# A change to a kernel

A Trainium2 kernel in raw Bass. Each change is traced through the code before it is run; then its result is given, and at the end why.

## The inputs

From the reference program:

~~~python
kernel_name = 'mk_conv_preact_d2_conv_nchw384_r2_e15f68'
~~~

The reference program's inputs, by name, type and shape:

~~~text
x: float32 [16, 192, 32, 32]
L0_conv_in_proj_w: float32 [844, 192]
L0_conv_conv_w: float32 [448, 1, 3, 3]
L0_conv_conv_b: float32 [448]
L0_conv_dt_bias: float32 [12]
L0_conv_A_log: float32 [12]
L0_conv_D: float32 [12]
L0_conv_norm_w: float32 [384]
L0_conv_norm_b: float32 [384]
L0_conv_out_proj_w: float32 [192, 384]
L1_conv_W_proj: float32 [416, 192]
L1_conv_b_proj: float32 [416]
L1_conv_A_log: float32 [192, 16]
L1_conv_D: float32 [192]
L1_conv_dt_bias: float32 [192]
L1_conv_W_out: float32 [192, 192]
L1_conv_b_out: float32 [192]
~~~

## The kernel

This version passes the check below. Parts that the changes do not touch are left out, as marked.

~~~python
from contextlib import ExitStack
import concourse.bass as bass
from concourse import mybir
ALU = mybir.AluOpType
ACT = mybir.ActivationFunctionType
F32 = mybir.dt.float32
BF16 = mybir.dt.bfloat16
AX_X = mybir.AxisListType.X
P = 128
B, C, H, W = 16, 192, 32, 32
L = H * W
Q = 128
NCH = L // Q
CB_ = C - P
GROUP = 6
GEPS = 1e-5
LEPS = 1e-5
DI = 384
NS = 32
NH = 12
HD = 32
XM = DI // P
CONVD = DI + 2 * NS
PROJ0 = 2 * DI + 2 * NS + NH
BC0, DT0 = 2 * DI, 2 * DI + 2 * NS
HPB = 4
NRB = NH // HPB
MASKED = -1e30
S1 = 16
PROJ1 = 2 * C + 2 * S1
BLK = 32
SG = P // BLK
NG = S1 // SG
NB = C // BLK
WB = P // BLK
HALF = L // 2
CPH = HALF // Q
HU = NG * NB
UNITS = 2 * HU
SLOTS = UNITS
FILLS = 8
FILL_AT = (0, 0, 1, 1, 1, 1, 2, 2)
FILL_COPY_AT = (0, 0, 1, 1, 2, 2, 3, 3)
CONV_ORDER = (0, 3, 1, 2)
CONV_AT = (3, 5, 7, 10)
IM_AT = (2, 3, 4, 7)
IM_FILLS = (2, 6, 4, 8)
CONV_BANKS = ((6, 7), (4, 5), (6, 7), (4, 5))
BC_CONV = 1
PW = W + 1
TAPW = 6
IML = (H + 2) * PW + 1
IMB = (H // 2 + 2) * PW + 1
STAGE = IML + 2
BSTAGE = IMB + 2
SSD_AT = 13
SSD_LAST = 9
PRE_AT = SSD_AT + 2 * (NCH - 1) + SSD_LAST
P1_AT = (4, 5, 6, 7)
EARLY_AT = 41
END_AT = (38, 10)
END_STEPS = 4
COL_DB, COL_D, COL_BC = C, 2 * P, 2 * C
WCOLS = 2 * C + 2 * S1
PIECE = (0, 2)
MID = 1
P1_PIECES = ("dA", "BC", "xA", "xdB")
P1_TILES = [(what, h) for what in P1_PIECES for h in range(2)]
BIAS = {"dA": 0, "xdB": 1, "xA": 2, "BC": 3}
K_D2, K_BC, K_XA, K_X2, K_MID = 2, 3, 5, 6, 8
K_ALL = len(P1_TILES)
BC_STORE_AT, MID_STORE_AT, LAST_STORE_AT = 5, 6, 8
OUT_AT = 19
SLOTS_DU, DRING, WRING, HRING, CRING = 4, 3, 2, 3, 6
LEAD = 3
BATCH = 2
BATCHES = UNITS // BATCH
HALF_BATCHES = HU // BATCH
WIDE = NG * WB
WIDE_BATCHES = WIDE // BATCH
def unit(i):
    p = i % HU
    if p < WIDE:
        return p // WB, p % WB
    return (p - WIDE) // (NB - WB), WB + (p - WIDE) % (NB - WB)
def last_of_group(i0, g):
    return i0 + WIDE + (NB - WB) * (g + 1) - 1
def block_load(i):
    return i // HU * NB + unit(i)[1]
FRONT_UNITS = 9
def decay_bank(i):
    if i < FRONT_UNITS:
        return (0, 1, None)[i % 3]
    if i >= 38:
        return i % 2
    return 6 + i % 2 if 31 <= i < 36 else None
DECAY_HOME = [(8 if i < FRONT_UNITS else i % DRING + 8) if decay_bank(i) is None else decay_bank(i) for i in range(UNITS)]
DECAY_BEFORE = [max((j for j in range(i - UNITS, i) if DECAY_HOME[j % UNITS] == DECAY_HOME[i])) for i in range(UNITS)]
LOADS = 2 * NB
FIRST_USE = [min(i for i in range(UNITS) if block_load(i) == j) for j in range(LOADS)]
LAST_USE = [max(i for i in range(UNITS) if block_load(i) == j) for j in range(LOADS)]
class Signal:
    def __init__(self, sem, per_image):
        self.sem, self.per_image = sem, per_image
    def at(self, n, k):
        return n * self.per_image + k
class Steps:
    def __init__(self, eng, raised, n):
        self.eng, self.raised, self.n, self.done = eng, raised, n, 0
    def __call__(self, ins):
        self.done += 1
        ins.then_inc(self.raised.sem, 1)
        self.eng.wait_ge(self.raised.sem, self.raised.at(self.n, self.done))
def build(nc, scratch, x_d, inw_d, cw_d, cb_d, dtb_d, alog0_d, d0_d, nw_d, nb_d, outw_d,
          wp_d, bp_d, alog1_d, d1_d, dtb1_d, wo_d, bo_d, out_d):
    with ExitStack() as ctx:
        def sb(name, shape, dt=F32):
            return ctx.enter_context(nc.sbuf_tensor(name, shape, dt))
        def sem(name):
            return ctx.enter_context(nc.semaphore(name))
        def sig(name, per_image):
            return Signal(sem(name), per_image)
        bank = [ctx.enter_context(nc.psum_tensor(f"bank{i}", [P, 512], F32)) for i in range(8)]
        B_GATE, B_OUT, B_YSUM = 0, 1, 2
        B_XY, B_CBT, B_STATE = 3, 4, 5
        B_LAST = ((6, 7), (0, 1))
        FILL_BANKS = (3, 4, 5)
        B_CSUM, B_DT = 3, 5
        ROW_BANKS = (6, 6, 7)
# ... lines 130 to 152 left out
        dtb = sb("dtb", [P, 1])
        dtt = sb("dtt", [P, HALF])
# ... lines 155 to 199 left out
        at = [0]
        def part(n):
            at[0] += n
            return ssd[:, at[0] - n:at[0]]
# ... lines 204 to 219 left out
        def decay_of(i):
            return dec[:, DECAY_HOME[i] - 8, :] if DECAY_HOME[i] >= 8 else bank[DECAY_HOME[i]][:, :]
# ... lines 222 to 224 left out
        bc_d = nc.dram_tensor("bc_rows", (2, S1, 2, HALF), F32, kind="Internal").ap()
        hst = sb("hst", [P, HRING, HALF])
        carry = sb("carry", [P, HU])
# ... lines 228 to 249 left out
        fill_ps = sig("fill_ps", FILLS)
        fill_copied = sig("fill_copied", FILLS)
        dtt_ready = sig("dtt_ready", 2)
# ... lines 253 to 307 left out
        scanned = sig("scanned", UNITS)
        carried = sig("carried", HU)
# ... lines 310 to 312 left out
        x1_ps = sig("x1_ps", 4)
# ... lines 314 to 322 left out
        def bc(ap, shape):
            return ap.to_broadcast(shape)
        def chunk_at(s, stage):
            c, odd = divmod(s - SSD_AT - stage, 2)
            return c if not odd and 0 <= c < NCH else -1
        def passes(eng, run):
            run(-1, 1, False, False, True, True)
            run(0, 0, True, False, True, True)
            with eng.Fori(0, (B - 4) // 2) as i:
                run(2 * i + 1, 1, True, True, True, True)
                run(2 * i + 2, 0, True, True, True, True)
            run(B - 3, 1, True, True, True, True)
            run(B - 2, 0, True, True, True, False)
            run(B - 1, 1, True, True, False, False)
            run(B, 0, False, True, False, False)
# ... lines 338 to 378 left out
        def _(sp):
            n = [0]
            def load(dst, src):
                sp.dma_start(dst, src, allow_slow_non_contiguous=True).then_inc(s_wload, 16)
                n[0] += 1
            def load_x(k):
                sp.dma_start(xa[:, :], x_d[k, 0:P, :]).then_inc(x_loaded.sem, 16)
                for h in range(2):
                    sp.dma_start(xb[h * CB_:(h + 1) * CB_, :], x_d[k, P:C, h * HALF:(h + 1) * HALF]).then_inc(x_loaded.sem, 16)
# ... lines 388 to 421 left out
            def column(dst, src):
                load(dst, src.rearrange("(p a) -> p a", a=1))
# ... lines 424 to 433 left out
            def keep(par, which, src, piece, done):
                if piece == MID:
                    for h in range(2):
                        sp.dma_start(kept[par, h, P:C, which, :],
                                     src[h * CB_:(h + 1) * CB_, MID, :]).then_inc(done.sem, 16)
                else:
                    h = piece // 2
                    sp.dma_start(kept[par, h, 0:P, which, :], src[:, piece, :]).then_inc(done.sem, 16)
            def keep_rows(h):
                for w in range(2):
                    sp.dma_start(bc_d[h, :, w, :], bcm[w * S1:(w + 1) * S1, h, :]).then_inc(kept_bc.sem, 16)
            def read_block(j, par):
                hf, k = divmod(j, NB)
                src = kept[par, hf, k * BLK:(k + 1) * BLK, :, :].rearrange("d k t -> d (k t)").unsqueeze(1)
                dst = durep[:, j % SLOTS_DU, :, :].rearrange("p k t -> p (k t)")
                sp.dma_start(dst, bc(src, [BLK, SG, 2 * HALF])).then_inc(du_read[j % SLOTS_DU].sem, 16)
            def read_rows(hf, g):
                src = bc_d[hf, SG * g:SG * (g + 1), :, :].rearrange("n w t -> n (w t)").unsqueeze(0)
                dst = bcrep[:, g, :, :].rearrange("p w t -> p (w t)")
                sp.dma_start(dst, bc(src, [BLK, SG, 2 * HALF])).then_inc(bc_read[g].sem, 16)
            def reads(b, s, par, prev):
# ... lines 455 to 460 left out
                if s == 1:
                    if prev:
                        sp.wait_ge(scanned.sem, scanned.at(b - 1, LAST_USE[LOADS - 2] + 1))
                    read_block(2, par)
                    read_rows(0, 1)
                if s == 2:
                    if prev:
                        sp.wait_ge(scanned.sem, scanned.at(b - 1, LAST_USE[LOADS - 1] + 1))
                    read_block(3, par)
                    if prev:
                        sp.wait_ge(hc_ready.sem, hc_ready.at(b - 1, last_of_group(HU, 2) + 1))
                    read_rows(0, 2)
                if s == 3:
                    if prev:
                        sp.wait_ge(hc_ready.sem, hc_ready.at(b - 1, last_of_group(HU, 3) + 1))
                    read_rows(0, 3)
                for j in range(SLOTS_DU, LOADS):
                    free = LAST_USE[j - SLOTS_DU]
                    if s == free + LEAD:
                        sp.wait_ge(scanned.sem, scanned.at(b, free + 1))
                        read_block(j, par)
                for g in range(NG):
# ... lines 483 to 500 left out
            def traffic(b, par, scan, end, first, load_next):
# ... lines 502 to 526 left out
                if first:
                    sp.wait_ge(u1_first.sem, u1_first.at(b + 1, 1))
                    keep(1 - par, 1, u1, 0, kept_first)
                    if scan:
                        sp.wait_ge(hc_ready.sem, hc_ready.at(b, last_of_group(HU, 0) + 1))
                    keep(1 - par, 0, delta, 0, kept_first)
                    sp.wait_ge(p1_copied.sem, p1_copied.at(b + 1, K_BC))
# ... lines 534 to 545 left out
        def _(pool):
            done = [0]
            def made_before(ins):
                done[0] += 1
                ins.then_inc(s_pool, 1)
                pool.wait_ge(s_pool, done[0])
# ... lines 552 to 554 left out
            made_before(nc.gpsimd.memset(dtt[:, :], 0.0))
            nc.gpsimd.memset(boc[:, :], 0.0).then_inc(s_const, 1)
            pool.wait_ge(s_const, 1)
            for t in (ident, identb, maskneg):
# ... lines 559 to 576 left out
            for t, off in ((ga[:, :], 0), (gb[0:CB_, :], P)):
# ... lines 578 to 580 left out
                made_before(nc.gpsimd.affine_select(out=v, in_=v, compare_op=ALU.is_ge, fill=0.0,
                                                    base=GROUP - 1 - off,
                                                    pattern=[[GROUP, 43], [0, GROUP]], channel_multiplier=-1))
            nc.gpsimd.memset(carry[:, :], 0.0).then_inc(s_const, 1)
            pool.wait_ge(s_const, 2)
            pool.wait_ge(s_prep, PREPS)
            def group_rstd(n, g):
                pool.wait_ge(gve_ready.sem, gve_ready.at(n, g + 1))
                nc.gpsimd.tensor_tensor(gr[:, :], gv[:, :], neghalf[:, :], ALU.pow).then_inc(grstd_ready.sem, 1)
            def scaled_x(n, c):
                pool.wait_ge(xt_copied.sem, xt_copied.at(n, c + 1))
                if c == 0:
                    pool.wait_ge(wend_ready.sem, wend_ready.at(n, 1))
                if c >= 2:
                    pool.wait_ge(state_ps.sem, state_ps.at(n, c - 1))
                nc.gpsimd.tensor_tensor(xw[:, c % 2, :].rearrange("p (h d) -> p h d", d=HD),
                                        xtok[:, c % 2, 0:DI].rearrange("p (h d) -> p h d", d=HD),
                                        bc(wend[:, c, :].unsqueeze(2), [P, NH, HD]), ALU.mult).then_inc(xw_ready.sem, 1)
            def layer_rstd(n, c):
                pool.wait_ge(lve_ready.sem, lve_ready.at(n, c + 1))
                k = slice(c % 2, c % 2 + 1)
                nc.gpsimd.tensor_tensor(lrs[:, k], lve[:, k], neghalf[:, 0:1], ALU.pow).then_inc(lrs_ready.sem, 1)
                pool.wait_ge(lrs_ready.sem, lrs_ready.at(n, c + 1))
                nc.gpsimd.tensor_tensor(lmr[:, k], lnm[:, k], lrs[:, k], ALU.mult).then_inc(lmr_ready.sem, 1)
            def first_block(n, s):
                c = chunk_at(s, 5)
                if c >= 0:
                    layer_rstd(n, c)
                c = chunk_at(s, 1)
                if c >= 0:
                    if c < NCH - 1:
                        scaled_x(n, c)
                if s == PRE_AT + 3:
                    group_rstd(n, 1)
            def second_half(n, s, par):
                for piece in (MID, 2):
                    if s == piece + 1:
                        pool.wait_ge(delta_ready.sem, delta_ready.at(n, piece + 1))
                        pool.wait_ge(p1_copied.sem, p1_copied.at(n, (K_MID, K_X2)[piece - 1]))
                        nc.gpsimd.tensor_tensor(u1[:, piece, :], delta[:, piece, :], xcm[:, piece, :], ALU.mult).then_inc(u1_later.sem, 1)
            def states_by_c(n, i, prev):
                hf, (g, k) = i // HU, unit(i)
                pool.wait_ge(scanned.sem, scanned.at(n, i + 1))
                if k == 0:
                    pool.wait_ge(bc_read[g].sem, bc_read[g].at(n, 16 * (hf + 1)))
                if i == last_of_group(0, 0):
                    pool.wait_ge(kept_bc.sem, kept_bc.at(n, 16 * 4))
                if i >= CRING or prev:
                    pool.wait_ge(y_sum_ps.sem, y_sum_ps.at(n, (i - CRING) // BATCH + 1))
                nc.gpsimd.tensor_tensor(hc[:, i % CRING, :], hst[:, i % HRING, :], bcrep[:, g, 1, :],
                                        ALU.mult).then_inc(hc_ready.sem, 1)
            def run(b, par, scan, end, first, more):
                for s in range(SLOTS if scan or first else 2):
                    if s < 2:
                        if end:
                            states_by_c(b - 1, UNITS - 2 + s, False)
                    elif scan:
                        states_by_c(b, s - 2, end)
                    if scan:
                        second_half(b, s, par)
                    if first:
                        first_block(b + 1, s)
                    if more and s == EARLY_AT + 4:
                        group_rstd(b + 2, 0)
            group_rstd(0, 0)
            passes(pool, run)
        @block.scalar
        def _(act):
            nc.scalar.preload_act_table_set(EXP_LN)
            act.wait_ge(s_const, 2)
            for j, (_, n, kn, outs) in enumerate(jobs):
                act.wait_ge(s_wps, j + 1)
                for dst, s, w in outs:
                    src = bank[j % 8][0:kn, s:s + w]
                    nc.scalar.copy(dst, src).then_inc(s_wev, 1)
            act.wait_ge(s_wload, 16 * NLOADS)
            nc.scalar.activation(aneg0[:, :], aneg0[:, :], ACT.Exp).then_inc(s_wev, 1)
            nc.scalar.activation(aneg1[:, :], aneg1[:, :], ACT.Exp).then_inc(s_wev, 1)
            nc.scalar.copy(ga[:, P + CB_:2 * P], ga[:, P:P + CB_]).then_inc(s_wev, 1)
            nc.scalar.copy(gb[0:CB_, P + CB_:2 * P], gb[0:CB_, P:P + CB_]).then_inc(s_wev, 1)
            act.wait_ge(s_wev, copies[-1] + 4)
            nc.scalar.copy(gb[CB_:P, 0:2 * P], gb[0:CB_, 0:2 * P]).then_inc(s_wev, 1)
            act.wait_ge(s_prep, PREPS)
            def staged(t, r0):
                return t[:, r0 * PW + 1:r0 * PW + 1 + 16 * PW].rearrange("p (r w) -> p r w", w=PW)[:, :, 0:W]
            def copy_conv(n, u):
                m = CONV_ORDER[u]
# ... lines 668 to 683 left out
            def copy_fill(n, k):
                ps = bank[FILL_BANKS[k % 3]]
                act.wait_ge(fill_ps.sem, fill_ps.at(n, k + 1))
                m, h = FILL_TILES[k]
                by_row = ps[:, :].rearrange("p (r w) -> p r w", w=W)
                if m == XM:
# ... lines 690 to 692 left out
                    r, other = 17 * PW + 1, bank[FILL_BANKS[(k - 1) % 3]]
                    nc.scalar.copy(bcst[1][0:2 * NS, 1:W + 1], other[0:2 * NS, HALF - W:HALF]).then_inc(fill_copied.sem, 1)
                    ins = nc.scalar.copy(bcst[0][0:2 * NS, r:r + W], ps[0:2 * NS, 0:W])
                else:
# ... lines 697 to 700 left out
            def exp_rows(n, c, r):
                act.wait_ge(row_ps.sem, row_ps.at(n, NRB * c + r + 1))
                if r == 0 and c == 0:
                    act.wait_ge(ncs_ready.sem, ncs_ready.at(n, 1))
                if r == 0 and c >= 2:
                    act.wait_ge(y_ps.sem, y_ps.at(n, c - 1))
                for k in range(HPB):
                    h = HPB * r + k
                    ins = nc.scalar.activation(att[:, c % 2, h, :], bank[ROW_BANKS[r]][:, k * Q:(k + 1) * Q], ACT.Exp,
                                               bias=ncs[:, c, h:h + 1])
                ins.then_inc(row_exp.sem, 1)
            def first_block(n, s, step, par, last, again):
# ... lines 713 to 751 left out
                if c >= 0:
                    exp_rows(n, c, 0)
                    act.wait_ge(xt_ps.sem, xt_ps.at(n, c + 1))
                    if c >= 2:
                        act.wait_ge(xw_ready.sem, xw_ready.at(n, c - 1))
                        act.wait_ge(state_ps.sem, state_ps.at(n, c - 1))
                    nc.scalar.copy(xtok[:, c % 2, :], bank[B_XY][:, :]).then_inc(xt_copied.sem, 1)
                c = chunk_at(s, 5)
                if c >= 0:
# ... lines 761 to 786 left out
            def softplus_parts(n, h, step):
                cc = slice(h, h + 1)
                act.wait_ge(p1_copied.sem, p1_copied.at(n, (1, K_MID, K_D2)[h]))
                act.wait_ge(y_ps.sem, y_ps.at(n, NCH))
                step(nc.scalar.activation(sp_e[:, cc, :], delta[:, cc, :], ACT.Abs))
                nc.scalar.activation(sp_e[:, cc, :], sp_e[:, cc, :], ACT.Exp, scale=-1.0).then_inc(spe_ready.sem, 1)
                act.wait_ge(spe_ready.sem, spe_ready.at(n, h + 1))
                nc.scalar.activation(sp_l[:, cc, :], sp_e[:, cc, :], ACT.Ln, bias=1.0).then_inc(spl_ready.sem, 1)
            def second_half(n, s, par, step):
                if s == 0:
                    softplus_parts(n, MID, step)
                if s == 1:
                    softplus_parts(n, 2, step)
            def decay(n, i, prev, first):
                (g, k), j = unit(i), block_load(i)
                if i == FIRST_USE[j]:
                    read = du_read[j % SLOTS_DU]
                    act.wait_ge(read.sem, read.at(n, 16 * (j // SLOTS_DU + 1)))
                free = DECAY_BEFORE[i]
                if free >= 0 or prev:
                    act.wait_ge(scanned.sem, scanned.at(n, free + 1))
                if first and i == 31:
                    act.wait_ge(row_exp.sem, row_exp.at(n + 1, NRB * NCH))
                if first and i == 38:
                    act.wait_ge(gated.sem, gated.at(n + 1, NCH))
                if first and i == 39:
                    act.wait_ge(x1_ready.sem, x1_ready.at(n + 1, 2 * NCH))
                nc.scalar.activation(decay_of(i), durep[:, j % SLOTS_DU, 0, :], ACT.Exp,
                                     scale=aneg1[:, g * NB + k:g * NB + k + 1]).then_inc(decay_ready.sem, 1)
            def keep_carry(n, i):
                act.wait_ge(scanned.sem, scanned.at(n, i + 1))
                nc.scalar.copy(carry[:, i:i + 1], hst[:, i % HRING, HALF - 1:HALF]).then_inc(carried.sem, 1)
            def copy_wide(n, hf):
                act.wait_ge(y_sum_ps.sem, y_sum_ps.at(n, HALF_BATCHES * hf + WIDE_BATCHES))
                nc.scalar.copy(y1a[:, :], bank[B_YSUM][:, :]).then_inc(y1_copied.sem, 1)
            def copy_rest(n, hf):
                r = slice(hf * CB_, (hf + 1) * CB_)
                act.wait_ge(y_sum_ps.sem, y_sum_ps.at(n, HALF_BATCHES * (hf + 1)))
                nc.scalar.copy(y1b[r, :], bank[B_YSUM][r, :]).then_inc(y1_copied.sem, 1)
            def finish(n, s, h, par):
                j = s - END_AT[h]
                t = slice(h * HALF, (h + 1) * HALF)
                if j == 1:
                    act.wait_ge(o1_ps.sem, o1_ps.at(n, 2 * h + 1))
                    nc.scalar.activation(x1a[par][:, t], bank[B_LAST[h][0]][:, :], ACT.Identity,
                                         bias=boc[:, 0:1]).then_inc(out_ready.sem, 1)
                if j == 3:
                    act.wait_ge(o1_ps.sem, o1_ps.at(n, 2 * h + 2))
                    r = slice(h * CB_, (h + 1) * CB_)
                    nc.scalar.activation(x1b[par][r, :], bank[B_LAST[h][1]][r, :], ACT.Identity,
                                         bias=boc[r, 1:2]).then_inc(out_ready.sem, 1)
            def run(b, par, scan, end, first, more):
                step = Steps(act, act_steps, b + 1)
                mid_step = Steps(act, act_mid_steps, b)
                for s in range(SLOTS if scan or first else END_AT[1] + END_STEPS):
                    if scan:
                        for i in (0, 1) if s == 0 else (s + 1,) if s + 1 < UNITS else ():
                            decay(b, i, end, first)
                        if 2 <= s < HU + 2:
                            keep_carry(b, s - 2)
                    if scan:
                        second_half(b, s, par, mid_step)
                    if first:
                        first_block(b + 1, s, step, 1 - par, scan, end)
                    if scan:
                        for hf in range(2):
                            if s == hf * HU + BATCH * WIDE_BATCHES + 2:
                                copy_wide(b, hf)
                        if s == HU + 2:
                            copy_rest(b, 0)
                    if end:
                        if s == 2:
                            copy_rest(b - 1, 1)
                        finish(b - 1, s, 1, 1 - par)
                    if scan:
                        finish(b, s, 0, par)
                assert not first or step.done == ACT_STEPS, step.done
            passes(act, run)
        @block.vector
        def _(dve):
            dve.wait_ge(s_const, 2)
            nc.vector.tensor_reduce(sel[:, :], ident[:, :].rearrange("p (c n) -> p c n", n=SG), AX_X, ALU.add).then_inc(s_prep, 1)
            nc.vector.tensor_reduce(eye, ident[:, :].rearrange("p (g c) -> p c g", c=BLK), AX_X, ALU.add).then_inc(s_prep, 1)
            dve.wait_ge(s_wload, 16 * NLOADS)
            dve.wait_ge(s_prep, 2)
# ... lines 872 to 880 left out
            dve.wait_ge(s_wev, copies[-1] + 5)
            nc.vector.tensor_scalar(gb[:, 0:2 * P], gb[:, 0:2 * P], 0.5, None, ALU.mult).then_inc(s_prep, 1)
            nc.vector.tensor_tensor(p1b[:, 0:2], p1b[:, 0:2], p1b[:, 4:6], ALU.add).then_inc(s_prep, 1)
            nc.vector.tensor_scalar(diag1a[:, :], ident[:, :], d1c[:, 0:1], None, ALU.mult).then_inc(s_prep, 1)
            nc.vector.tensor_scalar(diag1b[:, :], ident[:, :], d1c[:, 1:2], None, ALU.mult).then_inc(s_prep, 1)
            nc.vector.tensor_scalar(aneg0[:, :], aneg0[:, :], -1.0, None, ALU.mult).then_inc(s_prep, 1)
            nc.vector.tensor_scalar(aneg1[:, :], aneg1[:, :], -1.0, None, ALU.mult).then_inc(s_prep, 1)
            dve.wait_ge(s_prep, PREPS)
            def channel_stats(t, k, h):
                return nc.vector.bn_stats(st[:, k, h, :], t[:, h * HALF:(h + 1) * HALF])
            def channel_moments():
                nc.vector.memset(spare[:, :], 0.0)
                nc.vector.bn_aggr(mv[:, 0, :], st[:, 0, :, :].rearrange("p a s -> p (a s)")).then_inc(stats_ready.sem, 1)
                nc.vector.bn_aggr(mv[:, 1, :], st[:, 1, 0, :]).then_inc(stats_ready.sem, 1)
            def group_deviation(n, g, step):
                dve.wait_ge(gmean_ps.sem, gmean_ps.at(n, g + 1))
                step(nc.vector.tensor_scalar(gm[:, :], bank[4 - g][:, 0:2], 1.0 / GROUP, None, ALU.mult))
                step(nc.vector.tensor_tensor(gd[:, :], mv[:, :, 0], gm[:, :], ALU.subtract))
                step(nc.vector.tensor_tensor(gd[:, :], gd[:, :], gd[:, :], ALU.mult))
                nc.vector.tensor_tensor(gq[:, :], gd[:, :], mv[:, :, 1], ALU.add).then_inc(gdev_ready.sem, 1)
            def group_variance(n, g):
                dve.wait_ge(gvar_ps.sem, gvar_ps.at(n, g + 1))
                nc.vector.tensor_scalar(gv[:, :], bank[4][:, 2:4], 1.0 / GROUP, GEPS, ALU.mult, ALU.add).then_inc(gve_ready.sem, 1)
            def normalise_groups(n, g, ta, tb):
                dve.wait_ge(grstd_ready.sem, grstd_ready.at(n, g + 1))
                nc.vector.tensor_scalar(xna[:, :], ta, gm[:, 0:1], gr[:, 0:1], ALU.subtract, ALU.mult).then_inc(xn_ready.sem, 1)
                nc.vector.tensor_scalar(xnb[:, :], tb, gm[:, 1:2], gr[:, 1:2], ALU.subtract, ALU.mult).then_inc(xn_ready.sem, 1)
            def softplus(v, e, l, u, out, step):
                step(nc.vector.tensor_scalar(u, e, 1.0, None, ALU.add))
                step(nc.vector.scalar_tensor_tensor(u, u, -1.0, e, ALU.add, ALU.subtract))
                step(nc.vector.tensor_tensor(u, l, u, ALU.subtract))
                return nc.vector.scalar_tensor_tensor(out, v, 0.0, u, ALU.max, ALU.add)
            def carry_state(n, c, step):
                sv = state[0:NS, :].rearrange("p (h d) -> p h d", d=HD)
                dve.wait_ge(state_ps.sem, state_ps.at(n, c + 1))
                if c == 0:
                    nc.vector.tensor_copy(state[0:NS, :], bank[B_STATE][0:NS, 0:DI]).then_inc(state_ready.sem, 1)
                    return
                step(nc.vector.tensor_tensor(sv, sv, bc(cexp[0:NS, 1, c, :].unsqueeze(2), [NS, NH, HD]), ALU.mult))
                nc.vector.tensor_tensor(state[0:NS, :], state[0:NS, :], bank[B_STATE][0:NS, 0:DI], ALU.add).then_inc(state_ready.sem, 1)
            def from_state(n, c):
                dve.wait_ge(inter_ps.sem, inter_ps.at(n, c))
                nc.vector.tensor_tensor(yint[:, c % 2, :].rearrange("p (h d) -> p h d", d=HD),
                                        bank[B_STATE][:, 0:DI].rearrange("p (h d) -> p h d", d=HD),
                                        bc(cexp[:, 0, c, :].unsqueeze(2), [P, NH, HD]), ALU.mult).then_inc(yint_ready.sem, 1)
            def plus_dx(n, c):
                dve.wait_ge(y_ps.sem, y_ps.at(n, c + 1))
                for m in range(XM):
                    ins = nc.vector.scalar_tensor_tensor(ydx[:, m, :], xs[m][:, c * Q:(c + 1) * Q], dcol[:, m:m + 1],
                                                         bank[B_XY][:, m * Q:(m + 1) * Q], ALU.mult, ALU.add)
                ins.then_inc(ydx_ready.sem, 1)
            def chunk_output(n, c, step):
# ... lines 933 to 937 left out
                else:
                    dve.wait_ge(yint_ready.sem, yint_ready.at(n, c))
                    ins = nc.vector.tensor_tensor(y0[:, c % 2, :], yint[:, c % 2, :], bank[B_XY][:, 0:DI], ALU.add)
                ins.then_inc(y0_ready.sem, 1)
                dve.wait_ge(y0_ready.sem, y0_ready.at(n, c + 1))
                step(nc.vector.bn_stats(lst[:, c % 2, :], y0[:, c % 2, :]))
                nc.vector.memset(spare[:, :], 0.0)
                step(nc.vector.bn_aggr(lmv[:, c % 2, :], lst[:, c % 2, :]))
                nc.vector.tensor_scalar(lnm[:, c % 2:c % 2 + 1], lmv[:, c % 2, 0:1], -1.0, None, ALU.mult)
                nc.vector.tensor_scalar(lve[:, c % 2:c % 2 + 1], lmv[:, c % 2, 1:2], LEPS, None, ALU.add).then_inc(lve_ready.sem, 1)
            def attention(n, c):
                dve.wait_ge(row_exp.sem, row_exp.at(n, NRB * (c + 1)))
                dve.wait_ge(cb_ps.sem, cb_ps.at(n, c + 1))
                a = att[:, c % 2, :, :]
                nc.vector.tensor_tensor(a, a, bc(bank[B_CBT][:, 0:Q].unsqueeze(1), [P, NH, Q]), ALU.mult).then_inc(att_ready.sem, 1)
            def gate(n, c):
                dve.wait_ge(yt_made.sem, yt_made.at(n, c + 1))
                dve.wait_ge(z_ps.sem, z_ps.at(n, c + 1))
                yz = yzt[:, c % 2, :, :].rearrange("p m q -> p (m q)")
                nc.vector.tensor_tensor(yz, yz, bank[B_GATE][:, 0:DI], ALU.mult).then_inc(gated.sem, 1)
            def residual(n, c, par):
                dve.wait_ge(o0_ps.sem, o0_ps.at(n, c + 1))
                t = slice(c * Q, (c + 1) * Q)
                nc.vector.tensor_tensor(x1a[par][:, t], bank[B_OUT][:, 0:Q], xa[:, t], ALU.add).then_inc(x1_ready.sem, 1)
                r, t = slice(c // CPH * CB_, (c // CPH + 1) * CB_), slice(c % CPH * Q, (c % CPH + 1) * Q)
                nc.vector.tensor_tensor(x1b[par][r, t], bank[B_OUT][r, Q:2 * Q], xb[r, t], ALU.add).then_inc(x1_ready.sem, 1)
            def first_block_soon(n, s, step, par, last, again):
                if s == 0:
                    if last:
                        dve.wait_ge(p1_ps.sem, p1_ps.at(n - 1, K_ALL))
                    normalise_groups(n, 0, xa[:, :], xb[:, :])
                if s == 2:
                    dve.wait_ge(fill_ps.sem, fill_ps.at(n, 6))
                    for h in range(2):
                        nc.vector.tensor_scalar(dtt[(1 - h) * CB_:(1 - h) * CB_ + NH, :], bank[FILL_BANKS[(4 + h) % 3]][2 * NS:2 * NS + NH, :],
                                                dtb[2 * NS:2 * NS + NH, :], None, ALU.add).then_inc(dtt_ready.sem, 1)
                if s == 5:
                    dve.wait_ge(dtl_ready.sem, dtl_ready.at(n, 1))
                    step(softplus(dtx[:, :, :], dte[:, :, :], dtl[:, :, :], dtu[:, :, :], dt0[:, :, :], step))
                    nc.vector.tensor_tensor(da0[:, :, :], dt0[:, :, :], bc(aneg0[:, :].unsqueeze(1), [P, NCH, NH]),
                                            ALU.mult).then_inc(da_ready.sem, 1)
                if s == 6:
                    step(nc.vector.tensor_scalar(lndt[:, :, :], dt0[:, :, :], TINY, None, ALU.max))
                    dve.wait_ge(cs_ps.sem, cs_ps.at(n, 1))
                    step(nc.vector.tensor_copy(csum[:, :, :, :].rearrange("p a c h -> p (a c h)"),
                                               bank[B_CSUM][:, 0:2 * NCH * NH]))
                    nc.vector.tensor_tensor(wend[:, :, :], csum[:, 1, :, :], csum[:, 0, :, :], ALU.subtract).then_inc(csum_ready.sem, 1)
                if s == 8:
                    dve.wait_ge(lndt_ready.sem, lndt_ready.at(n, 1))
                    nc.vector.tensor_tensor(ncs[:, :, :], lndt[:, :, :], csum[:, 0, :, :], ALU.subtract).then_inc(ncs_ready.sem, 1)
                    dve.wait_ge(wexp_ready.sem, wexp_ready.at(n, 1))
                    nc.vector.tensor_tensor(wend[:, :, :], wend[:, :, :], dt0[:, :, :], ALU.mult).then_inc(wend_ready.sem, 1)
                c = chunk_at(s, 3)
                if 0 <= c < NCH - 1:
# ... lines 992 to 996 left out
                if c >= 0:
                    plus_dx(n, c)
                c = chunk_at(s, 2)
                if c >= 1:
                    from_state(n, c)
                if s == PRE_AT + 2:
                    group_deviation(n, 1, step)
                if s == PRE_AT + 3:
                    group_variance(n, 1)
                if s == PRE_AT + 4:
                    normalise_groups(n, 1, x1a[par][:, :], x1b[par][:, :])
            def loaded_stats(n, step):
                dve.wait_ge(x_loaded.sem, x_loaded.at(n, 48))
                for h in range(2):
                    channel_stats(xa, 0, h)
                step(channel_stats(xb, 1, 0))
                channel_moments()
            def first_block_later(n, s, step, par, again):
                c = chunk_at(s, 2)
                if c >= 0:
                    attention(n, c)
                c = chunk_at(s, 4)
                if c >= 0:
                    chunk_output(n, c, step)
                c = chunk_at(s, SSD_LAST)
                if c >= 0:
                    if c == 0 and again:
                        dve.wait_ge(stored.sem, stored.at(n - 2, 48))
                    residual(n, c, par)
                if c in (CPH - 1, NCH - 1):
                    h = c // CPH
                    dve.wait_ge(x1_ready.sem, x1_ready.at(n, 2 * (c + 1)))
                    channel_stats(x1a[par], 0, h)
                    if h:
                        step(channel_stats(x1b[par], 1, 0))
                        channel_moments()
                if s == PRE_AT + 6:
                    softplus_piece(n, 0, step)
                if s == PRE_AT + 7:
                    dve.wait_ge(delta_ready.sem, delta_ready.at(n, 1))
                    dve.wait_ge(p1_copied.sem, p1_copied.at(n, K_XA))
                    nc.vector.tensor_tensor(u1[:, 0, :], delta[:, 0, :], xcm[:, 0, :], ALU.mult).then_inc(u1_first.sem, 1)
            def softplus_piece(n, h, step):
                cc = slice(h, h + 1)
                dve.wait_ge(spl_ready.sem, spl_ready.at(n, h + 1))
                d = delta[:, cc, :]
                softplus(d, sp_e[:, cc, :], sp_l[:, cc, :], u1[:, cc, :], d, step).then_inc(delta_ready.sem, 1)
            def inputs(n, i, prev):
                hf, (g, k), j = i // HU, unit(i), block_load(i)
                if i == FIRST_USE[j]:
                    read = du_read[j % SLOTS_DU]
# ... lines 1048 to 1053 left out
                if i >= WRING or prev:
                    dve.wait_ge(scanned.sem, scanned.at(n, i - WRING + 1))
                nc.vector.tensor_tensor(wr[:, i % WRING, :], durep[:, j % SLOTS_DU, 1, :], bcrep[:, g, 0, :],
                                        ALU.mult).then_inc(w_made.sem, 1)
            def scan_unit(n, i, prev):
                hf, g = i // HU, i % HU
                dve.wait_ge(decay_ready.sem, decay_ready.at(n, i + 1))
                dve.wait_ge(w_made.sem, w_made.at(n, i + 1))
                if i >= HRING or prev:
                    dve.wait_ge(hc_ready.sem, hc_ready.at(n, i - HRING + 1))
                    if HRING <= i < HU + HRING:
                        dve.wait_ge(carried.sem, carried.at(n, i - HRING + 1))
                if hf:
                    dve.wait_ge(carried.sem, carried.at(n, g + 1))
                nc.vector.tensor_tensor_scan(hst[:, i % HRING, :], decay_of(i), wr[:, i % WRING, :],
                                             carry[:, g:g + 1] if hf else 0.0, ALU.mult, ALU.add).then_inc(scanned.sem, 1)
            early = Steps(dve, dve_early_steps, 0)
            loaded_stats(0, early)
            group_deviation(0, 0, early)
            group_variance(0, 0)
            def run(b, par, scan, end, first, more):
                step = Steps(dve, dve_steps, b + 1)
                early = Steps(dve, dve_early_steps, b + 2)
                mid_step = Steps(dve, dve_mid_steps, b)
                for s in range(SLOTS if scan or first else END_AT[1] + END_STEPS):
                    if first:
                        first_block_soon(b + 1, s, step, 1 - par, scan, end)
                    if s == 0:
                        if end:
                            scan_unit(b - 1, UNITS - 1, False)
                    elif scan:
                        scan_unit(b, s - 1, end)
                    if scan:
                        inputs(b, s, end)
                        for piece in (MID, 2):
                            if s == piece:
                                softplus_piece(b, piece, mid_step)
                    if first:
                        first_block_later(b + 1, s, step, 1 - par, end)
                    if more and s == EARLY_AT:
                        loaded_stats(b + 2, early)
                    if more and s == EARLY_AT + 2:
                        group_deviation(b + 2, 0, early)
                    if more and s == EARLY_AT + 3:
                        group_variance(b + 2, 0)
                assert not first or step.done == DVE_STEPS, step.done
            passes(dve, run)
        @block.tensor
        def _(pe):
# ... lines 1103 to 1110 left out
            def mm(out, lhsT, rhs, start, stop):
                return nc.tensor.matmul(out, lhsT, rhs, start=start, stop=stop, skip_group_check=True)
            def group_sum(out, stats):
                for m in range(2):
                    mm(out[:, m:m + 1], ga[:, m * P:(m + 1) * P], stats[0], True, False)
                    ins = mm(out[:, m:m + 1], gb[:, m * P:(m + 1) * P], stats[1], False, True)
                return ins
            def group_means(n, g):
                pe.wait_ge(stats_ready.sem, stats_ready.at(n, 2 * g + 2))
                group_sum(bank[4 - g][:, 0:2], (mv[:, 0, 0:1], mv[:, 1, 0:1])).then_inc(gmean_ps.sem, 1)
            def group_variances(n, g):
                pe.wait_ge(gdev_ready.sem, gdev_ready.at(n, g + 1))
                group_sum(bank[4][:, 2:4], (gq[:, 0:1], gq[:, 1:2])).then_inc(gvar_ps.sem, 1)
            def fill(n, k):
# ... lines 1125 to 1129 left out
                for h in range(2):
                    if k + h >= 3:
                        pe.wait_ge(fill_copied.sem, fill_copied.at(n, k + h - 2))
                    if k + h == 7:
                        pe.wait_ge(dtt_ready.sem, dtt_ready.at(n, 1))
                    mm(ps[h][0:w, :], wt0a[:, c0:c0 + w], xna[:, h * HALF:(h + 1) * HALF], True, False)
                for h in range(2):
                    rows = slice(h * CB_, (h + 1) * CB_)
                    mm(ps[h][0:w, :], wt0b[rows, m * P:m * P + w], xnb[rows, :], False, True).then_inc(fill_ps.sem, 1)
            def step_lengths(n):
                pe.wait_ge(dtt_ready.sem, dtt_ready.at(n, 2))
                pe.wait_ge(fill_copied.sem, fill_copied.at(n, 6))
                for c in range(CPH):
                    ins = nc.tensor.transpose(bank[B_DT][:, c * P:(c + 1) * P], dtt[:, c * Q:(c + 1) * Q], ident[:, :])
                ins.then_inc(dt_ps.sem, 1)
            def windows(v, p0, n):
                return v[:, p0:p0 + n * PW].rearrange("p (r w) -> p r w", w=PW)[:, :, 0:W]
# ... lines 1147 to 1172 left out
            def rows(n, c, r):
                ps = bank[ROW_BANKS[r]]
                for k in range(HPB):
                    h = HPB * r + k
                    nc.tensor.matmul(ps[:, k * Q:(k + 1) * Q], bc(csum[:, 0, c, h:h + 1], [P, P]), ident[:, :],
                                     start=(k == 0), stop=False, is_transpose=True, skip_group_check=True)
                mm(ps[:, :].rearrange("p (h q) -> p h q", q=Q), identb[:, :],
                   bc(maskneg[:, :].unsqueeze(1), [P, HPB, Q]), False, True).then_inc(row_ps.sem, 1)
            def transposed_x(n, c):
                t = slice(c * Q, (c + 1) * Q)
                if c == CPH:
                    pe.wait_ge(conv_done.sem, conv_done.at(n, 2 * len(CONV_ORDER)))
                if c >= 2:
                    pe.wait_ge(y0_ready.sem, y0_ready.at(n, c - 1))
                for m in range(XM):
                    nc.tensor.transpose(bank[B_XY][:, m * P:(m + 1) * P], xs[m][:, t], ident[:, :])
                nc.tensor.transpose(bank[B_XY][:, DI:DI + P], bs[:, t], ident[:, :]).then_inc(xt_ps.sem, 1)
            def b_by_c(n, c):
                t = slice(c * Q, (c + 1) * Q)
                if c >= 1:
                    pe.wait_ge(att_ready.sem, att_ready.at(n, c))
                if c >= 2:
                    pe.wait_ge(yt_made.sem, yt_made.at(n, c - 1))
                mm(bank[B_CBT][:, 0:Q], bs[:, t], cs_[:, t], True, True).then_inc(cb_ps.sem, 1)
            def own_state(n, c):
                pe.wait_ge(xw_ready.sem, xw_ready.at(n, c + 1))
                if c >= 1:
                    pe.wait_ge(yint_ready.sem, yint_ready.at(n, c))
                mm(bank[B_STATE][:, 0:DI], xtok[:, c % 2, DI:DI + P], xw[:, c % 2, :], True, True).then_inc(state_ps.sem, 1)
            def from_state(n, c):
                pe.wait_ge(state_ready.sem, state_ready.at(n, c))
                mm(bank[B_STATE][:, 0:DI], cs_[:, c * Q:(c + 1) * Q], state[:, :], True, True).then_inc(inter_ps.sem, 1)
            def chunk_output(n, c):
                t = slice(c * Q, (c + 1) * Q)
                if c < NCH - 1:
                    pe.wait_ge(xt_copied.sem, xt_copied.at(n, c + 2))
                else:
                    pe.wait_ge(y0_ready.sem, y0_ready.at(n, c))
                pe.wait_ge(att_ready.sem, att_ready.at(n, c + 1))
                for h in range(NH):
                    r0, q0 = h % HPB * HD, h // HPB * Q
                    ins = mm(bank[B_XY][r0:r0 + HD, q0:q0 + Q], xtok[:, c % 2, h * HD:(h + 1) * HD], att[:, c % 2, h, :],
                             True, True)
                ins.then_inc(y_ps.sem, 1)
            def output_by_token(n, c):
                pe.wait_ge(ydx_ready.sem, ydx_ready.at(n, c + 1))
                for m in range(XM):
                    ins = nc.tensor.transpose(bank[B_XY][:, m * Q:(m + 1) * Q], ydx[:, m, :], ident[:, :])
                ins.then_inc(yb_ps.sem, 1)
            def transposed_y(n, c):
                pe.wait_ge(ynorm_ready.sem, ynorm_ready.at(n, c + 1))
                if c + 1 < NCH:
                    pe.wait_ge(att_ready.sem, att_ready.at(n, c + 2))
                if c >= 1:
                    pe.wait_ge(yt_made.sem, yt_made.at(n, c))
                for m in range(XM):
                    ins = nc.tensor.transpose(bank[B_CBT][:, (m + 1) * Q:(m + 2) * Q],
                                              y0[:, c % 2, m * P:(m + 1) * P], ident[:, :])
                ins.then_inc(yt_ps.sem, 1)
            def gate(n, c):
                t = slice(c * Q, (c + 1) * Q)
                if c >= 1:
                    pe.wait_ge(gated.sem, gated.at(n, c))
                for m in range(XM):
                    o = bank[B_GATE][:, m * Q:(m + 1) * Q]
                    mm(o, wt0a[:, m * P:(m + 1) * P], xna[:, t], True, False)
                    ins = mm(o, wtz[:, c // CPH, m * P:(m + 1) * P], xnb[:, c % CPH * Q:(c % CPH + 1) * Q], False, True)
                ins.then_inc(z_ps.sem, 1)
            def projected(n, c):
                pe.wait_ge(gated.sem, gated.at(n, c + 1))
                if c >= 1:
                    pe.wait_ge(x1_ready.sem, x1_ready.at(n, 2 * c))
                r = c // CPH * CB_
                for m, (r, w) in enumerate(((0, P), (r, CB_))):
                    for j in range(XM):
                        ins = mm(bank[B_OUT][r:r + w, m * Q:(m + 1) * Q], wo0[:, j, m * P:m * P + w], yzt[:, c % 2, j, :],
                                 j == 0, j == XM - 1)
                ins.then_inc(o0_ps.sem, 1)
# ... lines 1251 to 1311 left out
            def project(n, j):
                what = P1_PIECES[j]
                c0, w = {"xA": (0, P), "xdB": (P, P), "dA": (COL_D, P), "BC": (COL_BC, 2 * S1)}[what]
                outs = [bank[P1_BANKS[2 * j + h]][(h * w if what == "BC" else 0):(h * w if what == "BC" else 0) + w, :]
                        for h in range(2)]
                for h in range(2):
                    mm(outs[h], wt1a[:, c0:c0 + w], xna[:, h * HALF:(h + 1) * HALF], True, False)
                for h in range(2):
                    rows = slice(h * CB_, (h + 1) * CB_)
                    mm(outs[h], wt1b[rows, c0:c0 + w], xnb[rows, :], False, True).then_inc(p1_ps.sem, 1)
            def start_rest(n, hf):
                r = slice(hf * CB_, (hf + 1) * CB_)
                pe.wait_ge(y1_copied.sem, y1_copied.at(n, 2 * hf + 1))
                pe.wait_ge(p1_copied.sem, p1_copied.at(n, K_MID))
                mm(bank[B_YSUM][r, :], diag1b[:, r], xcm[:, MID, :], True, False)
# ... lines 1327 to 1357 left out
            def run(b, par, scan, end, first, more):
                for s in range(SLOTS if scan or first else END_AT[1] + END_STEPS):
                    if s in (0, BATCH):
                        if end:
                            sum_states(b - 1, BATCHES - 2 + s // BATCH, False)
                    elif scan and s > 2 and (s - 2) % BATCH == 0:
                        sum_states(b, (s - 2) // BATCH - 1, end)
                    for hf in range(2):
                        if scan and s == hf * HU + WIDE + 3:
                            start_rest(b, hf)
                    if end:
                        if scan and s == END_AT[1]:
                            pe.wait_ge(scanned.sem, scanned.at(b, 8))
                        if not scan and s == END_AT[1]:
                            pe.wait_ge(scanned.sem, scanned.at(b - 1, UNITS))
                        finish(b - 1, s, 1, 1 - par)
                        if s == SSD_AT + 5:
                            pe.wait_ge(out_ready.sem, out_ready.at(b - 1, 4))
                    if scan:
                        if first and s == END_AT[0]:
                            pe.wait_ge(row_exp.sem, row_exp.at(b + 1, NRB * NCH))
                        if s == END_AT[0]:
                            pe.wait_ge(scanned.sem, scanned.at(b, 36))
                    if first:
                        first_block(b + 1, s, end if scan else None)
                    if scan:
                        finish(b, s, 0, par)
                    if more and s == EARLY_AT + 1:
                        pe.wait_ge(p1_copied.sem, p1_copied.at(b + 1, 4))
                        group_means(b + 2, 0)
                    if more and s == EARLY_AT + 2:
                        group_variances(b + 2, 0)
# ... lines 1390 to 1392 left out
EXP_LN = "natural_log_exp_and_others"
NLOADS = 79
PREPS = 14
DVE_STEPS = 35
DVE_EARLY_STEPS = 4
ACT_STEPS = 2
DVE_MID_STEPS = 6
ACT_MID_STEPS = 2
FILL_TILES = {k: (m, k % 2) for k, m in enumerate((0, 0, 1, 1, XM, XM, 2, 2))}
TINY = 1.1754944e-38
_INS = [("x", (B, C, L)), ("L0_conv_in_proj_w", (PROJ0, C)), ("L0_conv_conv_w", (CONVD, 9)),
# ... lines 1404 to 1408 left out
def kernel(**inputs):
# ... lines 1410 to 1415 left out
    for name, shape in _INS:
        a = _np.ascontiguousarray(inputs[name]).reshape(shape)
        arrays[f"in_{name}_dram"] = a
        args.append(nc.dram_tensor(f"in_{name}_dram", shape, _mybir.dt.from_np(a.dtype), kind="ExternalInput").ap())
    args.append(nc.dram_tensor("out_0_dram", (B, C, L), _mybir.dt.float32, kind="ExternalOutput").ap())
    scratch = nc.dram_tensor("scratch", (2, 2, C, L), _mybir.dt.float32, kind="Internal").ap()
# ... lines 1422 to 1425 left out
~~~

## The check

Each version is built for the chip and then run in the instruction-level simulator with its race detector on. The run must end, and the outputs must be finite and agree with the reference within bounds. A version can fail by a data race, a semaphore race, a deadlock, NaN or inf, wrong values, a read of memory that it has not written, or a refusal by the build. The simulator fills memory that was never written with NaN and refuses most reads of bytes that still belong to an earlier tile.

## Change 1, to the kernel above

~~~diff
--- before.py
+++ after.py
@@ -87,15 +87,17 @@
     return i0 + WIDE + (NB - WB) * (g + 1) - 1
 def block_load(i):
     return i // HU * NB + unit(i)[1]
-FRONT_UNITS = 9
+FRONT_UNITS, LEAD_UNITS = 8, 12
 def decay_bank(i):
     if i < FRONT_UNITS:
-        return (0, 1, None)[i % 3]
+        return (0, 1, None, None)[i % 4]
     if i >= 38:
         return i % 2
     return 6 + i % 2 if 31 <= i < 36 else None
-DECAY_HOME = [(8 if i < FRONT_UNITS else i % DRING + 8) if decay_bank(i) is None else decay_bank(i) for i in range(UNITS)]
+DECAY_HOME = [(i % 2 + 8 if i < FRONT_UNITS else i % DRING + 8) if decay_bank(i) is None else decay_bank(i) for i in range(UNITS)]
 DECAY_BEFORE = [max((j for j in range(i - UNITS, i) if DECAY_HOME[j % UNITS] == DECAY_HOME[i])) for i in range(UNITS)]
+def decays_made(s):
+    return min(max(min(s + 3, LEAD_UNITS), s + 2), UNITS)
 LOADS = 2 * NB
 FIRST_USE = [min(i for i in range(UNITS) if block_load(i) == j) for j in range(LOADS)]
 LAST_USE = [max(i for i in range(UNITS) if block_load(i) == j) for j in range(LOADS)]
@@ -629,6 +631,8 @@
                     pool.wait_ge(y_sum_ps.sem, y_sum_ps.at(n, (i - CRING) // BATCH + 1))
                 nc.gpsimd.tensor_tensor(hc[:, i % CRING, :], hst[:, i % HRING, :], bcrep[:, g, 1, :],
                                         ALU.mult).then_inc(hc_ready.sem, 1)
+                if hf == 0:
+                    nc.gpsimd.tensor_copy(carry[:, i:i + 1], hst[:, i % HRING, HALF - 1:HALF]).then_inc(carried.sem, 1)
             def run(b, par, scan, end, first, more):
                 for s in range(SLOTS if scan or first else 2):
                     if s < 2:
@@ -813,9 +817,6 @@
                     act.wait_ge(x1_ready.sem, x1_ready.at(n + 1, 2 * NCH))
                 nc.scalar.activation(decay_of(i), durep[:, j % SLOTS_DU, 0, :], ACT.Exp,
                                      scale=aneg1[:, g * NB + k:g * NB + k + 1]).then_inc(decay_ready.sem, 1)
-            def keep_carry(n, i):
-                act.wait_ge(scanned.sem, scanned.at(n, i + 1))
-                nc.scalar.copy(carry[:, i:i + 1], hst[:, i % HRING, HALF - 1:HALF]).then_inc(carried.sem, 1)
             def copy_wide(n, hf):
                 act.wait_ge(y_sum_ps.sem, y_sum_ps.at(n, HALF_BATCHES * hf + WIDE_BATCHES))
                 nc.scalar.copy(y1a[:, :], bank[B_YSUM][:, :]).then_inc(y1_copied.sem, 1)
@@ -840,10 +841,8 @@
                 mid_step = Steps(act, act_mid_steps, b)
                 for s in range(SLOTS if scan or first else END_AT[1] + END_STEPS):
                     if scan:
-                        for i in (0, 1) if s == 0 else (s + 1,) if s + 1 < UNITS else ():
+                        for i in range(decays_made(s - 1) if s else 0, decays_made(s)):
                             decay(b, i, end, first)
-                        if 2 <= s < HU + 2:
-                            keep_carry(b, s - 2)
                     if scan:
                         second_half(b, s, par, mid_step)
                     if first:
@@ -966,11 +965,6 @@
                     if last:
                         dve.wait_ge(p1_ps.sem, p1_ps.at(n - 1, K_ALL))
                     normalise_groups(n, 0, xa[:, :], xb[:, :])
-                if s == 2:
-                    dve.wait_ge(fill_ps.sem, fill_ps.at(n, 6))
-                    for h in range(2):
-                        nc.vector.tensor_scalar(dtt[(1 - h) * CB_:(1 - h) * CB_ + NH, :], bank[FILL_BANKS[(4 + h) % 3]][2 * NS:2 * NS + NH, :],
-                                                dtb[2 * NS:2 * NS + NH, :], None, ALU.add).then_inc(dtt_ready.sem, 1)
                 if s == 5:
                     dve.wait_ge(dtl_ready.sem, dtl_ready.at(n, 1))
                     step(softplus(dtx[:, :, :], dte[:, :, :], dtl[:, :, :], dtu[:, :, :], dt0[:, :, :], step))
@@ -1012,6 +1006,11 @@
                 step(channel_stats(xb, 1, 0))
                 channel_moments()
             def first_block_later(n, s, step, par, again):
+                if s == 2:
+                    dve.wait_ge(fill_ps.sem, fill_ps.at(n, 6))
+                    for h in range(2):
+                        nc.vector.tensor_scalar(dtt[(1 - h) * CB_:(1 - h) * CB_ + NH, :], bank[FILL_BANKS[(4 + h) % 3]][2 * NS:2 * NS + NH, :],
+                                                dtb[2 * NS:2 * NS + NH, :], None, ALU.add).then_inc(dtt_ready.sem, 1)
                 c = chunk_at(s, 2)
                 if c >= 0:
                     attention(n, c)
~~~

### Trace

1. The diff, hunk by hunk.
 - Constants: `FRONT_UNITS` goes from 9 to 8; `LEAD_UNITS = 12` and `decays_made` are new; `decay_bank` and `DECAY_HOME` change (banks 0 and 1, `dec` slots 8 to 10), and `DECAY_BEFORE` follows.
 - Pool: `states_by_c` gains a `tensor_copy` from `hst` to `carry` that raises `carried`.
 - Scalar: `keep_carry` is removed with its `scanned` wait; the decay loop follows `decays_made`.
 - Vector: the `dtt` additions (fill banks 4 and 5, `fill_ps`, `dtt_ready`) move from `first_block_soon` to `first_block_later`, still at s == 2.

2. Sizes: NB=6, WB=4, SG=4, NG=4, HU=24, UNITS=48, WIDE=16.
 - New homes for units 0..7: 0, 1, 8, 9, 0, 1, 8, 9.
 - Unit 8 is 10, 9 is 8, 10 is 9, 11 is 10, 12 is 8; then i%3+8 up to 30. Units 31..35 and 38..47 are as before.
 - `DECAY_BEFORE`: 0 → -2, 1 → -1, 2 → -12 (unit 36), 3 → -11 (unit 37), 4 → 0, 5 → 1, 6 → 2, 7 → 3, 8 → -19 (unit 29), 9 → 6, 10 → 7, 11 → 8, 12 → 9.
 - Slot indices remain within 8..10, which the old ring already reached.

3. `decays_made`: s=0 gives 3, s=1 gives 4, s=9 gives 12, s=10 gives 12, s=11 gives 13, s=46 and s=47 give 48. The ranges are 0..2 at s=0, unit s+2 up to s=9, nothing at s=10, unit s+1 from s=11, nothing at s=47. Every unit is issued once and in order, so `decay_ready.at(n, i + 1)` keeps its meaning.

4. Can a decay overwrite a home still being read? `if free >= 0 or prev: act.wait_ge(scanned.sem, scanned.at(n, free + 1))` covers each previous tenant, in both image parities. In the first scanned image negative frees have no wait, and there is no earlier decay then. Banks 0 and 1 are next taken by `finish(b - 1, s, 1, ...)` at s=10, after `scanned.at(b, 8)`; the last front user of those banks is now unit 5, so that wait is more than enough. Whether `dec` shares bytes with another buffer is on lines left out. In the old code slots 9 and 10 were written from unit 10 on, with only `scanned` waits visible.

5. Does decay 2 at s=0 wait on something that scalar itself produces later? Its `du_read[2]` comes from `read_block(2, par)` at the sync engine's s=1, behind `scanned.at(b - 1, 47)`. Block 2 is rows 64..95, part of piece 0, so it does not need the MID softplus that scalar issues afterwards. Decay 3 at s=1 needs `read_block(3, par)` at s=2, behind `scanned.at(b - 1, 48)`, raised by vector at s=0 from decay 47. In that branch the read precedes the `hc_ready` wait. The MID and last stores have constants 6 and 8; part of `traffic` and `reads` is left out. No cycle among printed lines.

6. The later lead decays.
 - s=2 to 5: units 4..7 wait for `scanned` 1..4, which vector reaches at its s=1..4.
 - s=7: unit 9 waits for 7, made at vector s=7. That needs vector's s=5 `dtl_ready` and s=6 `cs_ps`.
 - s=8: unit 10 waits for 8, made at vector s=8 after `lndt_ready` and `wexp_ready`.
 - s=9: unit 11 waits for 9, made at vector s=9.
 
 Would lndt and wexp come too late? The old decay 9 had home 8 with unit 8 before it, so at s=8 scalar already waited for `scanned` 9, beyond that same vector s=8 point and before scalar's `first_block` of s=8. The old version completes, so those signals come from scalar s of at most 7. For unit 9, old s=6 work was past `scanned` 5 (vector s=5), which places `dtl_ready` at scalar s of at most 5. No deadlock here.

7. What orderings go with `keep_carry`? At s=2..25 it waited `scanned` s-1. New decays wait the same at s=2..5 and s=11..25; s=7 waits 7 against 6, s=8 waits 8 against the old decay's 9, s=9 waits 9, so s=10 is covered by s=9. Only s=6 drops (from 5 to 4), and s=8 drops by one. Could scalar's `first_block` have relied on that? In `run(-1, ...)` it runs with `scan` false and no `scanned` waits at all, so its own chain must be closed by its own semaphores. The visible cross-image uses at these steps (`decay`, `finish` at 10) have explicit waits.

8. The Pool copy. Its source is covered by `pool.wait_ge(scanned.sem, scanned.at(n, i + 1))` at the top of `states_by_c`. Operands are [128,1] fp32 in SBUF, legal for this engine; the Trainium skill's GPSIMD page bars PSUM and warns about a core reading partitions another core wrote. Here each core reads its own partitions, written by vector and semaphore-guarded. The initial memset of `carry` is closed by `pool.wait_ge(s_const, 2)`.

9. Reuse around `carry`. Overwriting `hst` slot i%3 by scan i (3..26) waits `carried.at(n, i - HRING + 1)`, covering copies of units 0..23; scan 27 reuses unit 24, which has no copy. Scan 24+g waits `carried.at(n, g + 1)`. The next image's copy of `carry[:, i]` follows `scanned` of that image, hence after scan 24+i of the one before, since vector is FIFO and increments on completion. The copy runs when `hf == 0`, 24 times per image, equal to `HU`; only Pool raises `carried`. Pool's extra instruction follows the `hc` product whose count scan i already awaited, so no new dependency cycle appears.

10. The `dtt` move. It now follows scan 1, `inputs(b, 2)` and `softplus_piece(b, 2)` in vector's s=2. The last needs `spl_ready` from scalar s=1, after decay 3 (step 5). Do those need the tensor engine past fill 7, which waits `dtt_ready` 1? Scan 1 needs `hc_ready.at(b - 1, 47)`, a Pool s=0 product needing `y_sum_ps` batch 21 of the image before, made in the previous pass. Scalar s=0 and s=1 copies need fills 0..3 only, which tensor issues at its s=0 and 1. No cycle.

11. Bank safety after the move: fill 7 into bank 4 waits `dtt_ready` 1, `step_lengths` into bank 5 waits 2; the reads cover partitions 64..75, while scalar's printed copies of those banks read 0..63, different quadrants. With `scan` false the block still executes through `first_block_later`. It uses no `step`, so `DVE_STEPS` holds, and its position before vector's s=5 consumer is kept.

12. Weighing: no printed fault remains. The riskiest new access is decay 3 and 7 in `dec` slot 9 during early steps, closed by the `scanned.at(n, free + 1)` wait; residual doubt lies in the hidden placement of `dec` and the hidden sync traffic. The forecast is a pass.

Verdict before the run: it passes the check (chance of passing: 85 in 100).

### Result

The version passed the check. It also gave the right result on a Trainium2 chip.

## Why change 1 passed

A near version failed with a data race:

~~~text
PsumBankConflict: PSUM bank conflict (core 0): PE WRITE(bank0) and the earlier DVE READ(bank0) both use PSUM bank 0, partitions 0-31, and nothing orders them: the earlier instruction is DVE instruction #503 and engine PE is only synchronized with DVE instructions through #501.
[cut]
~~~

From that version to this one:

~~~diff
--- before.py
+++ after.py
@@ -88,5 +88,5 @@
 def block_load(i):
     return i // HU * NB + unit(i)[1]
-FRONT_UNITS = 12
+FRONT_UNITS, LEAD_UNITS = 8, 12
 def decay_bank(i):
     if i < FRONT_UNITS:
@@ -98,5 +98,5 @@
 DECAY_BEFORE = [max((j for j in range(i - UNITS, i) if DECAY_HOME[j % UNITS] == DECAY_HOME[i])) for i in range(UNITS)]
 def decays_made(s):
-    return min(max(min(s + 3, FRONT_UNITS), s + 2), UNITS)
+    return min(max(min(s + 3, LEAD_UNITS), s + 2), UNITS)
 LOADS = 2 * NB
 FIRST_USE = [min(i for i in range(UNITS) if block_load(i) == j) for j in range(LOADS)]
~~~

The place most easily broken is PSUM banks 0 and 1. Early units keep their decay there, and `B_LAST = ((6, 7), (0, 1))` gives the same banks to the tensor engine's `finish(b - 1, s, 1, 1 - par)` from s = 10. The printed guard there is `pe.wait_ge(scanned.sem, scanned.at(b, 8))`, which covers scans 0 to 7 only. With `FRONT_UNITS` = 8 and `(0, 1, None, None)[i % 4]`, the last early bank users are units 4 and 5. In the kernel before the change they were units 6 and 7, so the same wait covered them too.

The near version set `FRONT_UNITS = 12`, which put unit 8 in bank 0 and unit 9 in bank 1, past that count. Its message, a PE write of bank 0 against an unordered DVE read, fits. PE synced through #501 and the reader being #503 likely means scan 7, then the product of `inputs` for unit 8, then scan 8; the message does not name the pair.

The decider is in the code: a count wait protects only the units it counts. That touching one bank and quadrant together is an error comes from the PSUM skill page. `LEAD_UNITS` = 12 keeps the run-ahead of decays without extending bank use. The chip gave the right result for this version; no chip run of the near version is shown.

The trace in hindsight. The forecast was right. Step 4 decided it: banks 0 and 1 are next taken at s=10 after `scanned.at(b, 8)`, and the last front user of them is unit 5. Recounting the homes, `DECAY_BEFORE`, `decays_made` and the semaphore values of steps 2, 3 and 6 to 11 gives the same numbers. Step 12 named `dec` slot 9 as the riskiest access, while the near run points to the bank wait that step 4 had already closed. Doubts left on unprinted lines were the placement of `dec` and the sync engine's traffic in steps 4, 5 and 12; the pass settles them for the simulator and the chip run for that run. Step 7 leaned on `first_block` closing its own chain, partly unprinted.

To carry over. When units that park data in a PSUM bank are extended or renumbered, find the last unit in each bank and check that the count in the next owner's wait reaches it.
